# A change to a kernel

A Trainium2 kernel in raw Bass. Each change is traced through the code before it is run; then its result is given, and at the end why.

## The inputs

From the reference program:

~~~python
kernel_name = 'mk_metaformer_d2_conv_nhwc384_r4_db607d'
~~~

The reference program's inputs, by name, type and shape:

~~~text
x: float32 [16, 16, 16, 96]
L0_conv_qkv_w: float32 [288, 96]
L0_conv_qkv_b: float32 [288]
L0_conv_proj_w: float32 [96, 96]
L0_conv_proj_b: float32 [96]
L0_conv_logit_scale: float32 [12, 1, 1]
L0_conv_cpb_w1: float32 [128, 2]
L0_conv_cpb_b1: float32 [128]
L0_conv_cpb_w2: float32 [12, 128]
L0_ffn_W1: float32 [384, 96]
L0_ffn_b1: float32 [384]
L0_ffn_W2: float32 [96, 384]
L0_ffn_b2: float32 [96]
L1_conv_w_q: float32 [96, 96]
L1_conv_b_q: float32 [96]
L1_conv_w_off0: float32 [3, 3, 16, 96]
L1_conv_b_off0: float32 [96]
L1_conv_ln_g: float32 [96]
L1_conv_ln_b: float32 [96]
L1_conv_w_offp: float32 [16, 2]
L1_conv_w_k: float32 [96, 96]
L1_conv_b_k: float32 [96]
L1_conv_w_v: float32 [96, 96]
L1_conv_b_v: float32 [96]
L1_conv_w_o: float32 [96, 96]
L1_conv_b_o: float32 [96]
L1_ffn_gate_w: float32 [96, 4]
L1_ffn_gate_b: float32 [4]
L1_ffn_w1: float32 [4, 96, 384]
L1_ffn_b1: float32 [4, 384]
L1_ffn_w2: float32 [4, 384, 96]
L1_ffn_b2: float32 [4, 96]
~~~

## The kernel

This version passes the check below. Parts that the changes do not touch are left out, as marked.

~~~python
from contextlib import ExitStack
import concourse.bass as bass
from concourse import mybir
F32 = mybir.dt.float32
BF16 = mybir.dt.bfloat16
I32 = mybir.dt.int32
ALU = mybir.AluOpType
ACT = mybir.ActivationFunctionType
AX = mybir.AxisListType
RMAX = bass.bass_isa.ReduceOp.max
P = 128
IMAGES = 16
SIDE = 16
TOK = SIDE * SIDE
TILES = TOK // P
C = 96
HEADS = 12
HD = C // HEADS
PAIRS = HEADS // 2
SLOT = 64
SPLIT = 6 * HD
MASKROWS = 5
MAXCOL = SPLIT + MASKROWS
FULL = MAXCOL + 3
WIN = 64
# ... lines 26 to 33 left out
DG = 6
GC = C // DG
# ... lines 36 to 48 stand in the diff
        def sb(name, shape, dt=F32):
            return ctx.enter_context(nc.sbuf_tensor(name, shape, dt))
        ident = sb("ident", [P, P])
# ... lines 52 to 76 left out
        wkv = sb("wkv", [P, 2 * C])
        wo = sb("wo", [P, C])
        wg = sb("wg", [P, EXPERTS])
# ... lines 80 to 113 left out
        xraw = sb("xraw", [P, TILES, C])
        xin = sb("xin", [P, TILES, C])
        xres = sb("xres", [P, TILES, C])
# ... lines 117 to 119 left out
        b_xn = sb("b_xn", [P, TILES, C])
        f_xnt = sb("f_xnt", [P, TOK])
        b_xnt = sb("b_xnt", [P, TOK])
        xst = sb("xst", [P, TOK])
# ... lines 124 to 133 left out
        va = sb("va", [P, TILES, HEADS, 32])
        nm = sb("nm", [P, TILES, 2, PAIRS])
        nmr = sb("nmr", [P, TILES, 2, PAIRS])
        prob = sb("prob", [P, 4, 2, TOK])
        ot = sb("ot", [P, 3, TOK])
        rec = sb("rec", [P, TILES, HEADS])
        on = sb("on", [P, TILES, C])
        ont = sb("ont", [P, TOK])
        hb = sb("hb", [P, 3, MT, TOK])
        ycl = sb("ycl", [C, TOK])
        qpad = sb("qpad", [P, 3, SIDE + 2, SIDE])
        tn = sb("tn", [P, TILES, C])
        tnt = sb("tnt", [P, TOK])
        th = sb("th", [C, 2, TOK])
        hat = sb("hat", [C, 2, TOK])
        xz = sb("xz", [P, TILES, DG // 2, 2, 2 * GC])
# ... lines 150 to 155 stand in the diff
        eq = sb("eq", [P, TILES, EXPERTS, EXPERTS])
        acc = sb("acc", [P, TILES, C])
        ps = ctx.enter_context(nc.psum_tensor("ps", [P, 8, 512], F32))
        def bank_bf(b):
# ... lines 160 to 170 stand in the diff
            def __init__(self, name, n):
                self.sem = ctx.enter_context(nc.semaphore(name))
# ... lines 173 to 176 left out
        def signals(prefix, owner, **counts):
            for k, n in counts.items():
                made[prefix + k] = (Signal(prefix + k, n), owner)
        def plain_sem(name):
            return ctx.enter_context(nc.semaphore(name))
        weights_in = plain_sem("weights_in")
        bt_dma = plain_sem("bt_dma")
        bias_dma = plain_sem("bias_dma")
        setup_dve = plain_sem("setup_dve")
        setup_pool = plain_sem("setup_pool")
        setup_pe = plain_sem("setup_pe")
        setup_act = plain_sem("setup_act")
        gam = [plain_sem(f"gamma{n}") for n in range(2)]
        gam_all = [plain_sem(f"gamma_all{n}") for n in range(2)]
        gam_ready = [plain_sem(f"gamma_ready{n}") for n in range(2)]
        own_sems = {k: plain_sem(k) for k in ("dve_first", "dve_mid", "dve_last", "dve_sample", "pool_split")}
        signals("a_", "sp", x_in=48, x1_out=48)
        signals("a_", "dve", var=1, xn=1, qk=2, nm=2, prob=2, on=2, x1=1, var2=1, xn2=1, gm=1)
        signals("a_", "pool", rstd=1, va=1, split=1, rstd2=1)
        signals("a_", "act", xnt=1, sq=2, qkv_sb=2, v=1, copies=1, qt_sb=2, kt_sb=2, q2t_sb=2, exp=2, ot=1, ont=1,
                x2t_sb=1, y1_sb=1)
        signals("a_", "pe", xt=1, qkv=2, qt=2, kt=2, s=2, q2t=2, st=2, pv=1, otr=2, ontp=1, proj=1,
                x2t=1, y1=1)
# ... lines 200 to 212 stand in the diff
        def waits(eng, prefix, i):
            def w(name, k):
                sig = made[prefix + name][0]
                eng.wait_ge(sig.sem, sig.at(i, k))
            return w
# ... lines 218 to 221 left out
        settled = {k: plain_sem("settled_" + k) for k in ("sp", "pool", "pe")}
        def settle(eng, who):
            eng.sem_inc(settled[who], 1)
# ... lines 225 to 230 left out
        def run_pass(eng, order, behind, **parts):
            last = max(behind.values())
            def turn(j, there):
                turn_of(order, {c: p(j - behind[c]) for c, p in parts.items() if there(behind[c])})
            for j in range(1, last + 1):
                turn(j, lambda n: n < j)
            with eng.Fori(last + 1, IMAGES + 1) as j:
                turn(j, lambda n: True)
            for j in range(IMAGES + 1, IMAGES + last + 1):
                turn(j, lambda n: j - n <= IMAGES)
        def kept(i, k=0):
            return slots(i)[:, TILES * C * k:TILES * C * (k + 1)].rearrange("p (t c) -> p t c", c=C)
        def queries_keys(i):
            return slots(i)[:, TILES * C:3 * TILES * C].rearrange("p (n c) -> p n c", c=HD)
        def slots(i):
            return y1all[:, bass.ds(i - 1, 1)].rearrange("p a m n -> p (a m n)")
        class Own:
            def __init__(self, eng, sem):
                self.eng, self.sem, self.n = eng, own_sems[sem], 0
                eng.sem_clear(self.sem)
            def mark(self, ins):
                ins.then_inc(self.sem, 1)
                self.n += 1
                return self.n
            def wait(self, n):
                self.eng.wait_ge(self.sem, n)
            def link(self, ins):
                self.wait(self.mark(ins))
# ... lines 259 to 264 left out
        def _(sp):
            prime(sp, "sp")
            for t, name in loads:
                sp.dma_start(t[:], A[name]).then_inc(weights_in, 16)
            sp.wait_ge(setup_act, 2)
            sp.dma_start(bt_dram, bt_sb[:, :]).then_inc(bt_dma, 16)
            sp.wait_ge(bt_dma, 16)
            for rj in range(8):
                src = bass.AP(bt_dram.tensor, bt_dram.offset + rj * 15, [[1, 8], [REL, HEADS], [1, 7 * 15 + 8]])
                sp.dma_start(ebraw[rj * 8:rj * 8 + 8, :, 0:7 * 15 + 8], src).then_inc(bt_dma, 16)
            sp.wait_ge(setup_dve, DSETUP)
            sp.wait_ge(setup_pool, PZERO)
            for k in range(3):
                for t in range(TILES):
                    sp.dma_start(bias3[k:k + 1, :, t, :], bpart[:, k, 0:EXPERTS * C].rearrange("p (h n) -> p h n", h=2)).then_inc(bias_dma, 16)
                sp.dma_start(cbias3[k:k + 1, :], bpart[:, k, EXPERTS * C:]).then_inc(bias_dma, 16)
            cut = TOK - SHIFT * SIDE - P
            def shifted(i):
                base = (i - 1) * TOK
# ... lines 284 to 286 left out
            def project_a(i):
                w = waits(sp, "a_", i)
                w("xn", 0)
                settle(sp, "sp")
                for rows_, t, part in shifted(i):
                    sp.dma_start(xin[part, t, :], A["x"][rows_, :]).then_inc(S("a_x_in"), 16)
# ... lines 293 to 300 left out
            def finish_a(i):
                w = waits(sp, "a_", i)
# ... lines 303 to 305 left out
                settle(sp, "sp")
                for rows_, t, part in shifted(i):
                    sp.dma_start(x1_dram[rows_, :], xres[part, t, :]).then_inc(S("a_x1_out"), 16)
                for _ in range(ORDER_A.count("f") - 2):
                    yield
# ... lines 311 to 325 stand in the diff
                for axis in range(2):
                    sp.dma_start(hat_dram[axis].rearrange("r g q -> g r q"), hat[:, axis, :]).then_inc(S("c_hat_out"), 16)
                w("xst", 0)
# ... lines 329 to 346 stand in the diff
                    yield
            def experts_c(i):
                w = waits(sp, "c_", i)
                base = (i - 1) * TOK
                for _ in range(ORDER_C.count("e") - 1):
                    yield
                w("acc", 2)
# ... lines 354 to 360 stand in the diff
            g = nc.gpsimd
            prime(pool, "pool")
# ... lines 363 to 385 left out
            def power(half, ready):
                n = norms[half]
                g.tensor_tensor(n["rstd"][:], n["veps"][:], neghalf[:, 0:TILES], ALU.pow).then_inc(S(ready), 1)
            def values_in(w, values, ready):
                w("pv", 0)
                w("v", 1)
                settle(pool, "pool")
                g.tensor_copy(va[:, :, :, 0:HD], values).then_inc(ready, 1)
            def split(own, src, ready):
                st = stack[:].rearrange("p a t h c -> p (a t h) c")
# ... lines 396 to 406 left out
                g.tensor_copy(st[:, half[1], HD * 3:HD * 4], rs[:, half[1]]).then_inc(ready, 1)
# ... lines 408 to 423 left out
            def attend_a(i):
                values_in(waits(pool, "a_", i), v_new[:], S("a_va"))
# ... lines 426 to 435 left out
            run_pass(pool, ORDER_A, BEHIND_A, p=project_a, r=split_a, a=attend_a, f=finish_a)
            pool.wait_ge(gam[0], 1)
            g.partition_all_reduce(ggall[:, 0], gg[:, 0], P, RMAX).then_inc(gam_all[0], 1)
            pool.wait_ge(gam[1], 1)
# ... lines 440 to 447 stand in the diff
                w("var", 1)
                power("p", "c_rstd")
# ... lines 450 to 458 left out
                w("xst", 0)
                w("xn", 1)
                settle(pool, "pool")
                for odd in range(2):
                    ins = g.tensor_copy(xz[:, :, :, odd, GC * odd:GC * odd + GC],
# ... lines 464 to 500 stand in the diff
            v = nc.vector
            prime(dve, "dve")
# ... lines 503 to 525 left out
            for g in range(GROUPS):
                v.tensor_scalar(w1s[0:C, g1 * g:g1 * (g + 1)], w1[:, g1 * g:g1 * (g + 1)], wmean[0:C, 0, g:g + 1], None, ALU.subtract).then_inc(setup_dve, 1)
                v.tensor_scalar(w2s[:, :, gw * g:gw * (g + 1)], w2[:, :, gw * g:gw * (g + 1)], wmean[:, 1, g:g + 1], None, ALU.subtract).then_inc(setup_dve, 1)
# ... lines 529 to 538 left out
            def norm(half, own, srcs, eps, ready):
                n = norms[half]
                for t in range(TILES):
                    own.mark(v.bn_stats(n["stats"][:, t, :], srcs[t]))
                own.wait(own.n)
                for t in range(TILES):
                    own.mark(v.bn_aggr(n["mv"][:, t, :], n["stats"][:, t, :]))
                own.wait(own.n)
                v.tensor_scalar(n["veps"][:], n["mv"][:, :, 1], eps, None, ALU.add).then_inc(S(ready), 1)
            def normed(half, dst, srcs):
                n = norms[half]
                for t in range(TILES):
                    ins = v.tensor_scalar(dst[:, t, :], srcs[t], n["mv"][:, t, 0:1], n["rstd"][:, t:t + 1], ALU.subtract, ALU.mult)
                return ins
            def both(v_):
                return [v_[:, t, :] for t in range(TILES)]
            def negmax_parts(own, ts):
                part = lambda k: stack[:, 0, ts, :, MAXCOL + k].rearrange("p t (b a) -> p t a b", a=2)
# ... lines 557 to 642 left out
            def gammas(n, gm, qs):
# ... lines 644 to 650 left out
                v.tensor_copy(qs[:, 0:QIMG].rearrange("p (g n) -> p g n", n=GIMG),
                              gs[:, n].to_broadcast([P, GROUPS, GIMG])).then_inc(gam_ready[n], 1)
                dve.wait_ge(gam_ready[n], 1)
            dve.wait_ge(S("a_gm"), IMAGES + 1)
# ... lines 655 to 657 left out
            for n in range(QIMG + BLAG):
# ... lines 659 to 664 left out
                if n >= BLAG:
                    w("y2_sb", n - BLAG + 1)
                    v.tensor_reduce(gm2[0:C, n - BLAG:n - BLAG + 1], y2all[:, n - BLAG, :],
                                    AX.X, ALU.max, apply_absolute_value=True).then_inc(S("b_gm"), 1)
            dve.wait_ge(S("b_gm"), 2 * QIMG)
            gammas(1, gm2, qs2)
            def offsets_c(i):
                w = waits(dve, "c_", i)
# ... lines 673 to 675 left out
                v.tensor_scalar(ycl[:], ycl[:], -LIM, None, ALU.max).then_inc(S("c_ycl"), 1)
# ... lines 677 to 679 left out
                v.tensor_tensor(xin[:], xraw[:], tiles(0, C), ALU.add).then_inc(S("c_xadd"), 1)
# ... lines 681 to 686 left out
                normed("p", f_xn, both(xin)).then_inc(S("c_xn"), 1)
# ... lines 688 to 696 left out
                row = lambda x: x[:, :].rearrange("p (a c) -> p a c", a=1).to_broadcast([P, TILES, C])
                own.link(v.tensor_tensor(tn[:], tn[:], row(lng), ALU.mult))
                v.tensor_tensor(tn[:], tn[:], row(lnb), ALU.add).then_inc(S("c_cn"), 1)
# ... lines 700 to 702 left out
                w("hat_out", 0)
                w("tanh", 1)
                flat = lambda x: x[:].rearrange("p a n -> p (a n)")
                own.link(v.scalar_tensor_tensor(flat(th), flat(th), SIDE / 2.0, flat(posc), ALU.mult, ALU.add))
                own.link(v.scalar_tensor_tensor(flat(hat), flat(th), -1.0, flat(th), ALU.mult, ALU.min))
# ... lines 708 to 770 stand in the diff
                    mine = sc[:, t, :].to_broadcast([P, EXPERTS, EXPERTS])
                    own.mark(v.tensor_tensor(gt[:, t], other, mine, ALU.is_gt))
# ... lines 773 to 779 left out
                own.link(v.tensor_reduce(eq[:, :, :, 0], gt[:], AX.X, ALU.add))
                own.link(v.tensor_scalar(eq[:, :, :, 0], eq[:, :, :, 0], 1.5, None, ALU.is_lt))
                own.link(v.tensor_tensor(sc[:], sc[:], eq[:, :, :, 0], ALU.mult))
                yield
                own.link(v.tensor_reduce(scs[:], sc[:], AX.X, ALU.add))
# ... lines 785 to 791 stand in the diff
                        w("out", 0)
                    w("y", half + 1)
                    for e in range(2):
                        src = acc if half or e else xres
                        for t in range(TILES):
                            ins = v.scalar_tensor_tensor(acc[:, t, :], tiles(7, 2 * C)[:, t, C * e:C * e + C],
                                                         sc[:, t, 2 * half + e:2 * half + e + 1], src[:, t, :], ALU.mult, ALU.add)
                            if e == 0:
                                own.mark(ins)
                        if e == 0:
                            own.wait(own.n)
# ... lines 803 to 812 stand in the diff
            prime(act, "act")
# ... lines 814 to 838 left out
            def turned(w, sig, k, x, t, bank):
                w(sig, k)
                return a.copy(stackt[:, x, :, P * t:P * t + P], bank_bf(bank))
            def project_a(i):
# ... lines 843 to 845 left out
                a.copy(f_xnt[0:C, :], ps[0:C, 0, 0:TOK]).then_inc(S("a_xnt"), 1)
# ... lines 847 to 849 left out
                for t in range(TILES):
                    w("qkv", t + 1)
                    a.activation(sq[:, t].rearrange("p a h c -> p (a h c)"), ps[:, t, 0:2 * C], ACT.Square).then_inc(S("a_sq"), 1)
                    a.copy(qkv_sb[:, t, :], ps[:, t, 0:3 * C]).then_inc(S("a_qkv_sb"), 1)
                yield
                yield
            def split_a(i):
# ... lines 857 to 859 left out
                a.copy(v_new[:].rearrange("p t h c -> p t (h c)"), qkv_sb[:, :, 2 * C:3 * C]).then_inc(S("a_v"), 1)
# ... lines 861 to 865 left out
            def attend_a(i):
                w = waits(act, "a_", i)
                for t in range(TILES):
                    turned(w, "qt", t + 1, 0, t, 2 + 2 * t).then_inc(S("a_qt_sb"), 1)
                    turned(w, "kt", t + 1, 1, t, 3 + 2 * t).then_inc(S("a_kt_sb"), 1)
                yield
                yield
                for t in range(TILES):
                    turned(w, "q2t", t + 1, 0, t, 2 + 2 * t).then_inc(S("a_q2t_sb"), 1)
# ... lines 875 to 887 left out
            def finish_a(i):
# ... lines 889 to 891 left out
                a.copy(ont[0:C, :], ps[0:C, 6, 0:TOK]).then_inc(S("a_ont"), 1)
# ... lines 893 to 895 left out
                a.copy(b_xnt[0:C, :], ps[0:C, 6, 0:TOK]).then_inc(S("a_x2t_sb"), 1)
# ... lines 897 to 917 left out
            def offsets_c(i):
                w = waits(act, "c_", i)
# ... lines 920 to 922 left out
                a.copy(f_xnt[0:C, :], ps[0:C, 0, 0:TOK]).then_inc(S("c_xnt"), 1)
# ... lines 924 to 926 left out
                qc = ps[0:C, 0, 0:TOK].rearrange("p (r c) -> p r c", c=SIDE)
                a.copy(qpad[0:C, 0, 1:1 + SIDE, 1:SIDE], qc[:, :, 0:SIDE - 1])
                a.copy(qpad[0:C, 1, 1:1 + SIDE, :], qc)
                a.copy(qpad[0:C, 2, 1:1 + SIDE, 0:SIDE - 1], qc[:, :, 1:SIDE]).then_inc(S("c_qpad"), 1)
                a.copy(kept(i, 1), ps[:, 0, TOK:TOK + TILES * C].rearrange("p (t c) -> p t c", c=C)).then_inc(S("c_q_new"), 1)
# ... lines 932 to 939 left out
                a.copy(tnt[0:C, :], ps[0:C, 0, 0:TOK]).then_inc(S("c_tnt"), 1)
                yield
                w("offs", 1)
                a.activation(th[:].rearrange("p a n -> p (a n)"), ps[0:C, 0, :], ACT.Tanh).then_inc(S("c_tanh"), 1)
# ... lines 944 to 982 stand in the diff
                    a.activation(prob[:, u % 4].rearrange("p b n -> p (b n)"), ps[:, 4 + u % 2, :], ACT.Exp,
# ... lines 984 to 1006 stand in the diff
                        w("h1", 2 * e + k + 1)
                        a.activation(hb[:, e % 2].rearrange("p m n -> p (m n)")[:, 2 * TOK * k:2 * TOK * k + n_], ps[:, 6, 0:n_],
                                     ACT.Gelu).then_inc(S("c_h"), 1)
                        yield
# ... lines 1011 to 1017 stand in the diff
            prime(pe, "pe")
            def mm(o, l, r, start=True, stop=True):
                return m.matmul(o, l, r, start=start, stop=stop)
            def turn(bank, x, t):
                for b in range(PAIRS):
                    ins = m.transpose(bank_bf(bank)[:, b, :], stack[:, x, t].rearrange("p h c -> p (h c)")[:, P * b:P * b + P], identb[:])
                return ins
            def cols(t):
                return slice(P * t, P * t + P)
# ... lines 1027 to 1029 left out
            mm(ps[0:C, 0, 0:GROUPS], onesm[0:C, 0:C], wsum[0:C, :]).then_inc(setup_pe, 1)
            pe.wait_ge(setup_dve, 8)
            mm(ps[:, 0, 0:GROUPS], onesm[:, :], wsum[:, :]).then_inc(setup_pe, 1)
            mm(ps[:, 1, 0:REL], cpb_w1[:], table[:]).then_inc(setup_pe, 1)
            pe.wait_ge(setup_act, 1)
            mm(ps[0:HEADS, 2, 0:REL], cpb_w2[:], hid_t[:]).then_inc(setup_pe, 1)
# ... lines 1036 to 1045 left out
            def project_a(i):
# ... lines 1047 to 1055 left out
                for t in range(TILES):
                    mm(ps[:, t, 0:3 * C], f_xnt[:, cols(t)], wqkv[:]).then_inc(S("a_qkv"), 1)
# ... lines 1058 to 1062 left out
            def attend_a(i):
# ... lines 1064 to 1067 left out
                for t in range(TILES):
                    turn(2 + 2 * t, 0, t).then_inc(S("a_qt"), 1)
                    turn(3 + 2 * t, 1, t).then_inc(S("a_kt"), 1)
# ... lines 1071 to 1099 left out
                for t in range(TILES):
                    w("prob", t + 1)
                    settle(pe, "pe")
                    for h in range(HEADS):
                        for k in range(2):
                            at = (h % 2) * PAIRS * WIN + (h // 2) * WIN
                            to = (3 * t + h // 4) * WIN
# ... lines 1107 to 1149 left out
            def offsets_c(i):
                w = waits(pe, "c_", i)
# ... lines 1152 to 1164 left out
                mm(ps[0:C, 0, 0:TOK], wq[:], f_xnt[:]).then_inc(S("c_qc"), 1)
# ... lines 1166 to 1188 left out
                w("tnt", 1)
                for k in range(2):
                    ins = mm(ps[0:C, 0, TOK * k:TOK * k + TOK], woffp[:, k, :], tnt[:])
                ins.then_inc(S("c_offs"), 1)
# ... lines 1193 to 1281 stand in the diff
                for t in range(TILES):
                    for s in range(3):
# ... lines 1284 to 1321 stand in the diff
                        for k in range(MT):
                            ins = mm(tiles(7, 2 * C)[:, t, C * (e % 2):C * (e % 2) + C], hb[:, e % 2, k, cols(t)], we2[:, e, k, :],
# ... lines 1324 to 1330 left out
                for e in range(1, EXPERTS):
# ... lines 1332 to 1334 left out
                    yield
                    up(e, 1)
# ... lines 1337 to 1343 stand in the diff
    c["ident"] = np.eye(P, dtype=np.float32)
    perm = np.zeros((P, P), np.float32)
# ... lines 1346 to 1377 left out
def _layout(a):
    import numpy as np
    row = lambda v: np.asarray(v).reshape(1, -1)
# ... lines 1381 to 1398 left out
    w0 = np.asarray(a["L1_conv_w_off0"]).reshape(9, GC, C)
    wc = np.zeros((C, 9, C), w0.dtype)
    wp = np.asarray(a["L1_conv_w_offp"])
    wf = np.zeros((C, 2, C), wp.dtype)
# ... lines 1403 to 1410 stand in the diff
    L["wkv"] = full(np.concatenate([a["L1_conv_w_k"], a["L1_conv_w_v"]], 1),
                   np.concatenate([row(a["L1_conv_b_k"]), row(a["L1_conv_b_v"])], 1))
    L["wo"] = full(a["L1_conv_w_o"], row(a["L1_conv_b_o"]))
    L["wg"] = full(a["L1_ffn_gate_w"], row(a["L1_ffn_gate_b"]))
# ... lines 1415 to 1435 left out
~~~

## The check

Each version is built for the chip and then run in the instruction-level simulator with its race detector on. The run must end, and the outputs must be finite and agree with the reference within bounds. A version can fail by a data race, a semaphore race, a deadlock, NaN or inf, wrong values, a read of memory that it has not written, or a refusal by the build. The simulator fills memory that was never written with NaN and refuses most reads of bytes that still belong to an earlier tile.

## Change 1, to the kernel above

~~~diff
--- before.py
+++ after.py
@@ -36,13 +36,13 @@
 EXPERTS = 4
 REL = 15 * 15
 SHIFT = 4
-ORDER_A = "afafpfaafprfrarpp"
-ORDER_C = "eeeoeeosaeaasaseeeoaaeeeaooseoeaokokkeaeassaaooaaoaoao"
+ORDER_A = "apfaffapfrarpfapr"
+ORDER_C = "eeeeeeeeeeeeaaaaaaaaaaaakkkbbbbbbbbbsssssssssoooooooooooo"
 HBUFS = 3
 YBANKS = 4
 BLAG = 2
 BEHIND_A = dict(p=0, r=1, a=2, f=3)
-BEHIND_C = dict(o=0, s=1, k=2, a=3, e=4)
+BEHIND_C = dict(o=0, s=1, k=2, b=2, a=3, e=4)
 def build_program(nc, A, out):
     ctx = ExitStack()
     with ctx:
@@ -150,6 +150,7 @@
         haty = sb("haty", [P, TILES, DG, TOK])
         hatx = sb("hatx", [P, DG, TOK])
         sc = sb("sc", [P, TILES, EXPERTS])
+        gl = sb("gl", [P, TILES, EXPERTS])
         scm = sb("scm", [P, TILES])
         scs = sb("scs", [P, TILES])
         gt = sb("gt", [P, TILES, EXPERTS, EXPERTS])
@@ -160,11 +161,9 @@
             return ps[:, b, 0:384].bitcast(BF16).rearrange("p (a c) -> p a c", c=P)
         def tile_probs(t):
             return prob[:, 2 * t:2 * t + 2].rearrange("p a b c -> p (a b c)")[:, 0:HEADS * WIN]
-        def score_bank(n):
-            return 2 if n % 2 else 4
         def tiles(b, n):
             return ps[:, b, 0:TILES * n].rearrange("p (t c) -> p t c", c=n)
-        x1_dram = nc.dram_tensor("x1_scratch", [IMAGES * TOK, C], F32).ap()
+        x1_dram = nc.dram_tensor("x1_scratch", [(IMAGES + 1) * TOK, C], F32).ap()
         hat_dram = nc.dram_tensor("hat_scratch", [2, SIDE, DG, TOK], F32).ap()
         bt_dram = nc.dram_tensor("bt_scratch", [HEADS, REL], F32).ap()
         class Signal:
@@ -200,13 +199,13 @@
         signals("b_", "dve", cl=QIMG, gm=QIMG)
         signals("b_", "act", h=QIMG, y2_sb=QIMG)
         signals("b_", "pe", y2=QIMG)
-        signals("c_", "sp", x_in=16, hat_out=32, hat_in=48, out=16)
-        signals("c_", "dve", ycl=1, xadd=1, var=1, xn=1, cvar=1, cn=1, hat=1, mul=4, nm=12, parts=1,
+        signals("c_", "sp", x_in=16, hat_out=32, hat_in=96, out=16)
+        signals("c_", "dve", ycl=1, xadd=1, var=1, xn=1, cvar=1, cn=1, hat=1, mul=DG, nm=12, parts=1,
                 on=2, x3=1, var3=1, xn3=1, gsub=1, acc=2)
-        signals("c_", "pool", rstd=1, crstd=1, xz=1, pmul=2, va=1, split=1, rstd3=1)
-        signals("c_", "act", xnt=1, qpad=1, q_new=1, cg=1, tnt=1, tanh=1, xst_sb=1, k_sb=1, v=1,
+        signals("c_", "pool", rstd=1, crstd=1, xz=1, va=1, split=1, rstd3=1)
+        signals("c_", "act", xnt=1, qpad=1, q_new=1, cg=1, tnt=1, tanh=1, xst_sb=1, kv_sb=2,
                 copies=1, qt_sb=2, kt_sb=2, q2t_sb=2, exp=12, ot=3, ont=1, x3t_sb=1, gexp=1, h=8)
-        signals("c_", "pe", yt=1, xt=1, qc=1, q=1, conv=1, tt=1, offs=1, xst=1, kv=1,
+        signals("c_", "pe", yt=1, xt=1, qc=1, q=1, conv=1, tt=1, offs=1, xst=1, kv=2,
                 qt=2, kt=2, s=12, q2t=2, st=12, pv=12, otr=2, ontp=1, proj=1, x3t=1, gate=1, h1=8, y=2)
         def S(name):
             return made[name][0].sem
@@ -311,15 +310,14 @@
             run_pass(sp, ORDER_A, BEHIND_A, p=project_a, r=split_a, a=attend_a, f=finish_a)
             sp.wait_ge(S("a_x1_out"), (IMAGES + 1) * 48)
             sp.wait_ge(gam_ready[1], 1)
+            sp.dma_start(xraw[:, :, :], x1_dram[0:TOK, :].rearrange("(t p) c -> p t c", p=P)).then_inc(S("c_x_in"), 16)
             def offsets_c(i):
                 w = waits(sp, "c_", i)
-                base = (i - 1) * TOK
-                w("xadd", 0)
+                yield
+                w("xadd", 1)
                 settle(sp, "sp")
-                sp.dma_start(xraw[:, :, :], x1_dram[bass.ds(base, TOK), :].rearrange("(t p) c -> p t c", p=P)).then_inc(S("c_x_in"), 16)
-                yield
-                yield
-                for _ in range(ORDER_C.count("o") - 3):
+                sp.dma_start(xraw[:, :, :], x1_dram[bass.ds(i * TOK, TOK), :].rearrange("(t p) c -> p t c", p=P)).then_inc(S("c_x_in"), 16)
+                for _ in range(ORDER_C.count("o") - 2):
                     yield
                 w("hat", 1)
                 settle(sp, "sp")
@@ -329,18 +327,23 @@
                 settle(sp, "sp")
                 w("hat_out", 32)
                 settle(sp, "sp")
-                row = DG * TOK
-                src = bass.AP(hat_dram.tensor, hat_dram.offset + SIDE * row, [[0, SIDE // 2], [row, SIDE], [1, row]])
-                sp.dma_start(hatx[:].rearrange("p g q -> p (g q)"), src).then_inc(S("c_hat_in"), 16)
-                for t in range(TILES):
-                    src = bass.AP(hat_dram.tensor, hat_dram.offset + t * (SIDE // 2) * row, [[row, SIDE // 2], [0, SIDE], [1, row]])
-                    sp.dma_start(haty[:, t].rearrange("p g q -> p (g q)"), src).then_inc(S("c_hat_in"), 16)
+                row, part = DG * TOK, DG // 2 * TOK
+                for odd in range(2):
+                    gs_ = slice(odd * DG // 2, (odd + 1) * DG // 2)
+                    src = bass.AP(hat_dram.tensor, hat_dram.offset + SIDE * row + odd * part, [[0, SIDE // 2], [row, SIDE], [1, part]])
+                    sp.dma_start(hatx[:, gs_].rearrange("p g q -> p (g q)"), src).then_inc(S("c_hat_in"), 16)
+                    for t in range(TILES):
+                        src = bass.AP(hat_dram.tensor, hat_dram.offset + t * (SIDE // 2) * row + odd * part, [[row, SIDE // 2], [0, SIDE], [1, part]])
+                        sp.dma_start(haty[:, t, gs_].rearrange("p g q -> p (g q)"), src).then_inc(S("c_hat_in"), 16)
                 yield
             def sample_c(i):
                 for _ in range(ORDER_C.count("s")):
                     yield
             def split_c(i):
-                for _ in range(3):
+                for _ in range(ORDER_C.count("k")):
+                    yield
+            def scores_c(i):
+                for _ in range(ORDER_C.count("b")):
                     yield
             def attend_c(i):
                 for _ in range(ORDER_C.count("a")):
@@ -354,7 +357,7 @@
                 settle(sp, "sp")
                 sp.dma_start(out[bass.ds(base, TOK), :].rearrange("(t p) c -> p t c", p=P), acc[:, :, :]).then_inc(S("c_out"), 16)
                 yield
-            run_pass(sp, ORDER_C, BEHIND_C, o=offsets_c, s=sample_c, k=split_c, a=attend_c, e=experts_c)
+            run_pass(sp, ORDER_C, BEHIND_C, o=offsets_c, s=sample_c, k=split_c, b=scores_c, a=attend_c, e=experts_c)
             sp.wait_ge(S("c_out"), (IMAGES + 1) * 16)
         @block.gpsimd
         def _(pool):
@@ -440,8 +443,6 @@
             g.partition_all_reduce(ggall[:, 1], gg[:, 1], P, RMAX).then_inc(gam_all[1], 1)
             g.memset(stack[:, :, :, :, SPLIT:MAXCOL], 0.0).then_inc(setup_pool, 1)
             pool.wait_ge(setup_pool, PSETUP + 1)
-            def weights(g_):
-                return haty[:, :, g_, :], hatx[:, g_:g_ + 1, :].to_broadcast([P, TILES, TOK])
             def offsets_c(i):
                 w = waits(pool, "c_", i)
                 yield
@@ -464,37 +465,37 @@
                                         f_xn[:].rearrange("p t (b a k) -> p t b a k", a=2, k=GC)[:, :, :, odd, :])
                 ins.then_inc(S("c_xz"), 1)
                 yield
-                yield
             def sample_c(i):
-                w = waits(pool, "c_", i)
-                w("hat_in", 48)
-                for g_ in (1, 3):
-                    y, x = weights(g_)
-                    g.tensor_tensor(y, y, x, ALU.mult).then_inc(S("c_pmul"), 1)
-                    yield
-                for _ in range(ORDER_C.count("s") - 2):
+                for _ in range(ORDER_C.count("s")):
                     yield
             def split_c(i):
                 w = waits(pool, "c_", i)
                 own = Own(pool, "pool_split")
-                w("k_sb", 1)
+                w("kv_sb", 2)
                 w("q_new", 1)
                 w("q2t", 0)
                 settle(pool, "pool")
                 yield from split(own, queries_keys(i), S("c_split"))
                 yield
+            def scores_c(i):
+                for _ in range(ORDER_C.count("b")):
+                    yield
             def attend_c(i):
-                values_in(waits(pool, "c_", i), kept(i, 3).rearrange("p t (h c) -> p t h c", c=HD), S("c_va"))
-                for _ in range(16):
-                    yield
-            def experts_c(i):
                 w = waits(pool, "c_", i)
-                yield
+                w("pv", 0)
+                w("kv_sb", 2)
+                settle(pool, "pool")
+                g.tensor_copy(va[:, :, :, 0:HD], kept(i, 3).rearrange("p t (h c) -> p t h c", c=HD)).then_inc(S("c_va"), 1)
+                for _ in range(9):
+                    yield
                 w("var3", 1)
                 power("s", "c_rstd3")
-                for _ in range(15):
-                    yield
-            run_pass(pool, ORDER_C, BEHIND_C, o=offsets_c, s=sample_c, k=split_c, a=attend_c, e=experts_c)
+                for _ in range(ORDER_C.count("a") - 9):
+                    yield
+            def experts_c(i):
+                for _ in range(ORDER_C.count("e")):
+                    yield
+            run_pass(pool, ORDER_C, BEHIND_C, o=offsets_c, s=sample_c, k=split_c, b=scores_c, a=attend_c, e=experts_c)
         @block.vector
         def _(dve):
             import math
@@ -708,63 +709,66 @@
                 v.tensor_scalar(flat(hat), flat(hat), 1.0, 0.0, ALU.add, ALU.max).then_inc(S("c_hat"), 1)
                 yield
                 yield
-                yield
             def sample_c(i):
                 w = waits(dve, "c_", i)
-                w("hat_in", 48)
-                for g in (0, 2, 4, 5):
+                for g in range(DG):
+                    if g % 3 == 0:
+                        w("hat_in", 48 * (g // 3 + 1))
                     x = hatx[:, g:g + 1, :].to_broadcast([P, TILES, TOK])
                     v.tensor_tensor(haty[:, :, g, :], haty[:, :, g, :], x, ALU.mult).then_inc(S("c_mul"), 1)
                     yield
-                for _ in range(ORDER_C.count("s") - 4):
+                for _ in range(ORDER_C.count("s") - DG):
                     yield
             def split_c(i):
-                for _ in range(3):
-                    yield
-            def attend_c(i):
+                for _ in range(ORDER_C.count("k")):
+                    yield
+            def scores_c(i):
                 w = waits(dve, "c_", i)
                 own = Own(dve, "dve_mid")
+                yield
                 yield
                 for u in range(12):
                     t, pq, a = u // 6, u // 2 % 3, u % 2
                     w("s", u + 1)
-                    v.tensor_reduce(nm[:, t, a, 2 * pq:2 * pq + 2], ps[:, score_bank(u // 2) + a, :].rearrange("p (b n) -> p b n", n=TOK),
+                    v.tensor_reduce(nm[:, t, a, 2 * pq:2 * pq + 2], ps[:, 2 + a, :].rearrange("p (b n) -> p b n", n=TOK),
                                     AX.X, ALU.max, negate=True).then_inc(S("c_nm"), 1)
                     if a:
                         yield
                 w("nm", 12)
                 negmax_parts(own, slice(0, TILES)).then_inc(S("c_parts"), 1)
                 yield
-                for u in range(6):
-                    yield
-                yield
+            def attend_c(i):
+                w = waits(dve, "c_", i)
+                own = Own(dve, "dve_last")
+                for _ in range(7):
+                    yield
                 w("ontp", 0)
                 for t in range(TILES):
                     w("otr", t + 1)
                     divide(own, t, 4 + t).then_inc(S("c_on"), 1)
                 yield
+                yield
+                w("proj", 1)
+                w("acc", -1)
+                v.tensor_tensor(xres[:], kept(i), tiles(5, C), ALU.add).then_inc(S("c_x3"), 1)
+                w("x3", 1)
+                norm("s", own, both(xres), 1e-5, "c_var3")
+                yield
+                w("rstd3", 1)
+                normed("s", b_xn, both(xres)).then_inc(S("c_xn3"), 1)
+                yield
+                w("gate", 1)
+                own.link(v.tensor_copy(gl[:], tiles(5, EXPERTS)))
+                own.link(v.tensor_reduce(scm[:], gl[:], AX.X, ALU.max))
+                v.tensor_tensor(gl[:], gl[:], scm[:].to_broadcast([P, TILES, EXPERTS]), ALU.subtract).then_inc(S("c_gsub"), 1)
+                yield
             def experts_c(i):
                 w = waits(dve, "c_", i)
-                own = Own(dve, "dve_last")
-                yield
-                w("proj", 1)
-                w("acc", 0)
-                v.tensor_tensor(xres[:], kept(i), tiles(7, C), ALU.add).then_inc(S("c_x3"), 1)
-                w("x3", 1)
-                norm("s", own, both(xres), 1e-5, "c_var3")
-                yield
-                w("rstd3", 1)
-                normed("s", b_xn, both(xres)).then_inc(S("c_xn3"), 1)
-                yield
-                w("gate", 1)
-                own.link(v.tensor_copy(sc[:], tiles(7, EXPERTS)))
-                own.link(v.tensor_reduce(scm[:], sc[:], AX.X, ALU.max))
-                v.tensor_tensor(sc[:], sc[:], scm[:].to_broadcast([P, TILES, EXPERTS]), ALU.subtract).then_inc(S("c_gsub"), 1)
-                yield
+                own = Own(dve, "dve_first")
                 w("gexp", 1)
-                own.link(v.tensor_reduce(scs[:], sc[:], AX.X, ALU.add))
+                own.link(v.tensor_reduce(scs[:], gl[:], AX.X, ALU.add))
                 own.link(v.reciprocal(scs[:], scs[:]))
-                own.link(v.tensor_tensor(sc[:], sc[:], scs[:].to_broadcast([P, TILES, EXPERTS]), ALU.mult))
+                own.link(v.tensor_tensor(sc[:], gl[:], scs[:].to_broadcast([P, TILES, EXPERTS]), ALU.mult))
                 yield
                 for t in range(TILES):
                     other = sc[:, t:t + 1, :].to_broadcast([P, EXPERTS, EXPERTS])
@@ -785,7 +789,7 @@
                 own.link(v.tensor_scalar(scs[:], scs[:], 1e-9, None, ALU.add))
                 own.link(v.reciprocal(scs[:], scs[:]))
                 own.link(v.tensor_tensor(sc[:], sc[:], scs[:].to_broadcast([P, TILES, EXPERTS]), ALU.mult))
-                for _ in range(3):
+                for _ in range(4):
                     yield
                 for half in range(2):
                     if half == 0:
@@ -803,10 +807,10 @@
                     ins.then_inc(S("c_acc"), 1)
                     if half == 0:
                         w("acc", 1)
-                        for _ in range(5):
+                        for _ in range(ORDER_C.count("e") - 8):
                             yield
                 yield
-            run_pass(dve, ORDER_C, BEHIND_C, o=offsets_c, s=sample_c, k=split_c, a=attend_c, e=experts_c)
+            run_pass(dve, ORDER_C, BEHIND_C, o=offsets_c, s=sample_c, k=split_c, b=scores_c, a=attend_c, e=experts_c)
         @block.scalar
         def _(act):
             a = nc.scalar
@@ -944,39 +948,45 @@
                 yield
                 yield
                 yield
-                yield
             def sample_c(i):
                 w = waits(act, "c_", i)
-                for _ in range(ORDER_C.count("s") - 2):
+                for _ in range(7):
                     yield
                 w("xst", 1)
                 a.copy(xst[0:C, :], ps[0:C, 1, 0:TOK]).then_inc(S("c_xst_sb"), 1)
-                yield
-                w("kv", 1)
-                kv = tiles(1, 2 * C)
-                a.copy(kept(i, 2), kv[:, :, 0:C]).then_inc(S("c_k_sb"), 1)
-                a.copy(kept(i, 3), kv[:, :, C:2 * C]).then_inc(S("c_v"), 1)
-                yield
+                for t in range(TILES):
+                    w("kv", t + 1)
+                    a.copy(slots(i)[:, 2 * TILES * C:].rearrange("p (a t c) -> p t a c", a=2, c=C)[:, t],
+                           ps[:, 1, 0:2 * C].rearrange("p (a c) -> p a c", a=2)).then_inc(S("c_kv_sb"), 1)
+                    yield
             def split_c(i):
                 w = waits(act, "c_", i)
                 w("q2t", 0)
                 w("q_new", 1)
-                w("k_sb", 1)
+                w("kv_sb", 2)
                 copies(queries_keys(i), S("c_copies"))
-                for _ in range(3):
-                    yield
+                for _ in range(ORDER_C.count("k")):
+                    yield
+            def scores_c(i):
+                w = waits(act, "c_", i)
+                w("st", 0)
+                for t in range(TILES):
+                    turned(w, "qt", t + 1, 0, t, 2).then_inc(S("c_qt_sb"), 1)
+                    turned(w, "kt", t + 1, 1, t, 3).then_inc(S("c_kt_sb"), 1)
+                    yield
+                for _ in range(6):
+                    yield
+                for t in range(TILES):
+                    turned(w, "q2t", t + 1, 0, t, 2 + t).then_inc(S("c_q2t_sb"), 1)
+                yield
             def attend_c(i):
                 w = waits(act, "c_", i)
-                for t in range(TILES):
-                    turned(w, "qt", t + 1, 0, t, 2 + 2 * t).then_inc(S("c_qt_sb"), 1)
-                    turned(w, "kt", t + 1, 1, t, 3 + 2 * t).then_inc(S("c_kt_sb"), 1)
-                yield
-                for u in range(6):
-                    yield
-                for t in range(TILES):
-                    turned(w, "q2t", t + 1, 0, t, 2 + t).then_inc(S("c_q2t_sb"), 1)
-                yield
+                def values_out(s):
+                    w("pv", 4 * (s + 1))
+                    a.copy(ot[:, s, :], ps[:, 1, TOK:2 * TOK]).then_inc(S("c_ot"), 1)
                 for u in range(12):
+                    if u in (6, 10):
+                        values_out(u // 4 - 1)
                     w("st", u + 1)
                     if u >= 4:
                         w("pv", u - 3)
@@ -984,23 +994,22 @@
                                  scale=float(HD) ** -0.5).then_inc(S("c_exp"), 1)
                     if u % 2:
                         yield
-                for s in range(3):
-                    w("pv", (8, 8, 12)[s])
-                    a.copy(ot[:, s, :], ps[:, 2 + s // 2, TOK * (s % 2):TOK * (s % 2) + TOK]).then_inc(S("c_ot"), 1)
-                yield
+                values_out(2)
+                yield
+                yield
+                w("ontp", 1)
+                a.copy(ont[0:C, :], ps[0:C, 4, 0:TOK]).then_inc(S("c_ont"), 1)
+                yield
+                yield
+                w("x3t", 1)
+                w("h1", 0)
+                a.copy(b_xnt[0:C, :], ps[0:C, 4, 0:TOK]).then_inc(S("c_x3t_sb"), 1)
+                yield
+                w("gsub", 1)
+                a.activation(gl[:], gl[:], ACT.Exp).then_inc(S("c_gexp"), 1)
                 yield
             def experts_c(i):
                 w = waits(act, "c_", i)
-                w("ontp", 1)
-                a.copy(ont[0:C, :], ps[0:C, 6, 0:TOK]).then_inc(S("c_ont"), 1)
-                yield
-                yield
-                yield
-                w("x3t", 1)
-                a.copy(b_xnt[0:C, :], ps[0:C, 6, 0:TOK]).then_inc(S("c_x3t_sb"), 1)
-                w("gsub", 1)
-                a.activation(sc[:], sc[:], ACT.Exp).then_inc(S("c_gexp"), 1)
-                yield
                 for e in range(EXPERTS):
                     for k in range(2):
                         n_ = (2, 1)[k] * TOK
@@ -1011,7 +1020,7 @@
                         if e and k == 0:
                             yield
                 yield
-            run_pass(act, ORDER_C, BEHIND_C, o=offsets_c, s=sample_c, k=split_c, a=attend_c, e=experts_c)
+            run_pass(act, ORDER_C, BEHIND_C, o=offsets_c, s=sample_c, k=split_c, b=scores_c, a=attend_c, e=experts_c)
         @block.tensor
         def _(pe):
             m = nc.tensor
@@ -1193,89 +1202,95 @@
                 yield
                 yield
                 yield
-                yield
             def sample_c(i):
                 w = waits(pe, "c_", i)
-                yield
-                yield
-                yield
-                w("v", 0)
+                for _ in range(3):
+                    yield
+                w("kv_sb", 0)
                 w("xz", 1)
                 for odd in range(2):
-                    w("mul", (3, 4)[odd])
-                    if odd:
-                        w("pmul", 2)
+                    w("mul", 3 * (odd + 1))
                     settle(pe, "pe")
                     for t in range(TILES):
                         for b in range(DG // 2):
-                            ins = mm(ps[32 * b:32 * b + 32, 1, 0:TOK], xz[:, t, b, odd, :], haty[:, t, 2 * b + odd, :],
+                            ins = mm(ps[32 * b:32 * b + 32, 1, 0:TOK], xz[:, t, b, odd, :], haty[:, t, DG // 2 * odd + b, :],
                                      t == 0 and odd == 0, t == TILES - 1 and odd == 1)
                     if odd == 0:
-                        yield
+                        for _ in range(3):
+                            yield
                 ins.then_inc(S("c_xst"), 1)
                 yield
                 w("xst_sb", 1)
                 for t in range(TILES):
-                    ins = mm(tiles(1, 2 * C)[:, t, :], xst[:, cols(t)], wkv[:])
-                ins.then_inc(S("c_kv"), 1)
-                yield
+                    if t:
+                        w("kv_sb", t)
+                    mm(ps[:, 1, 0:2 * C], xst[:, cols(t)], wkv[:]).then_inc(S("c_kv"), 1)
+                    yield
             def split_c(i):
-                for _ in range(3):
-                    yield
-            def attend_c(i):
+                for _ in range(ORDER_C.count("k")):
+                    yield
+            def scores_c(i):
                 w = waits(pe, "c_", i)
                 w("split", 1)
                 w("copies", 1)
-                w("ot", 0)
-                w("on", 0)
-                for t in range(TILES):
-                    turn(2 + 2 * t, 0, t).then_inc(S("c_qt"), 1)
-                    turn(3 + 2 * t, 1, t).then_inc(S("c_kt"), 1)
-                yield
+                w("q2t_sb", 0)
+                for t in range(TILES):
+                    if t:
+                        w("qt_sb", t)
+                        w("kt_sb", t)
+                        settle(pe, "pe")
+                    turn(2, 0, t).then_inc(S("c_qt"), 1)
+                    turn(3, 1, t).then_inc(S("c_kt"), 1)
+                    yield
                 w("qt_sb", 2)
                 w("kt_sb", 2)
+                settle(pe, "pe")
                 for n in range(6):
                     t, pq = n // 3, n % 3
-                    if n >= 2:
-                        w("nm", 2 * (n - 1))
-                    for b in range(2):
-                        for a in range(2):
-                            r = slice(SLOT * a, SLOT * a + SPLIT)
-                            ins = mm(ps[:, score_bank(n) + a, TOK * b:TOK * b + TOK],
+                    for a in range(2):
+                        if n:
+                            w("nm", 2 * (n - 1) + a + 1)
+                        r = slice(SLOT * a, SLOT * a + SPLIT)
+                        for b in range(2):
+                            ins = mm(ps[:, 2 + a, TOK * b:TOK * b + TOK],
                                      stackt[r, 0, 2 * pq + b, cols(t)], stackt[r, 1, 2 * pq + b, :])
-                            if b:
-                                ins.then_inc(S("c_s"), 1)
+                        ins.then_inc(S("c_s"), 1)
                     yield
                 w("parts", 1)
                 for t in range(TILES):
                     turn(2 + t, 0, t).then_inc(S("c_q2t"), 1)
                 yield
-                w("q2t_sb", 2)
-                w("va", 1)
+            def attend_c(i):
+                w = waits(pe, "c_", i)
                 def values(n):
                     pq, k = n // 2, n % 2
+                    if k == 0:
+                        w("ot", pq)
+                    w("exp", 2 * n + 2)
+                    settle(pe, "pe")
                     for b in range(2):
                         for a in range(2):
                             h = 2 * b + a
-                            ins = mm(ps[32 * h:32 * h + 32, 2 + pq // 2, TOK * (pq % 2):TOK * (pq % 2) + TOK],
+                            ins = mm(ps[32 * h:32 * h + 32, 1, TOK:2 * TOK],
                                      va[:, k, 4 * pq + h, :], prob[:, (2 * n + a) % 4, b, :], k == 0, k == 1)
                             if b:
                                 ins.then_inc(S("c_pv"), 1)
+                w("q2t_sb", 2)
+                w("gsub", 0)
+                w("va", 1)
                 for n in range(6):
                     pq, k = n // 2, n % 2
-                    if n >= 1:
-                        w("exp", 2 * n)
-                    for b in range(2):
-                        for a in range(2):
-                            r = slice(SLOT * a, SLOT * a + FULL)
+                    for a in range(2):
+                        if n:
+                            w("exp", 2 * (n - 1) + a + 1)
+                        r = slice(SLOT * a, SLOT * a + FULL)
+                        for b in range(2):
                             ins = mm(ps[:, 4 + a, TOK * b:TOK * b + TOK],
                                      stackt[r, 1, 2 * pq + b, cols(k)], stackt[r, 0, 2 * pq + b, :])
-                            if b:
-                                ins.then_inc(S("c_st"), 1)
-                    if n >= 1:
+                        ins.then_inc(S("c_st"), 1)
+                    if n:
                         values(n - 1)
                     yield
-                w("exp", 12)
                 values(5)
                 yield
                 w("ot", 3)
@@ -1284,38 +1299,38 @@
                         ins = m.transpose(ps[:, 4 + t, cols(s)], ot[:, s, cols(t)], ident[:])
                     ins.then_inc(S("c_otr"), 1)
                 yield
+                w("on", 2)
+                for t in range(TILES):
+                    ins = m.transpose(ps[0:C, 4, cols(t)], on[:, t, :], ident[:])
+                ins.then_inc(S("c_ontp"), 1)
+                yield
+                w("ont", 1)
+                for t in range(TILES):
+                    ins = mm(tiles(5, C)[:, t, :], ont[:, cols(t)], wo[:])
+                ins.then_inc(S("c_proj"), 1)
+                yield
+                w("xn3", 1)
+                for t in range(TILES):
+                    ins = m.transpose(ps[0:C, 4, cols(t)], b_xn[:, t, :], ident[:])
+                ins.then_inc(S("c_x3t"), 1)
+                yield
+                w("x3t_sb", 1)
+                for t in range(TILES):
+                    ins = mm(tiles(5, EXPERTS)[:, t, :], b_xnt[:, cols(t)], wg[:])
+                ins.then_inc(S("c_gate"), 1)
+                yield
             def experts_c(i):
                 w = waits(pe, "c_", i)
-                w("acc", 0)
-                w("on", 2)
-                for t in range(TILES):
-                    ins = m.transpose(ps[0:C, 6, cols(t)], on[:, t, :], ident[:])
-                ins.then_inc(S("c_ontp"), 1)
-                yield
-                w("ont", 1)
-                for t in range(TILES):
-                    ins = mm(tiles(7, C)[:, t, :], ont[:, cols(t)], wo[:])
-                ins.then_inc(S("c_proj"), 1)
-                yield
-                w("xn3", 1)
-                for t in range(TILES):
-                    ins = m.transpose(ps[0:C, 6, cols(t)], b_xn[:, t, :], ident[:])
-                ins.then_inc(S("c_x3t"), 1)
-                yield
-                w("x3t_sb", 1)
-                for t in range(TILES):
-                    ins = mm(tiles(7, EXPERTS)[:, t, :], b_xnt[:, cols(t)], wg[:])
-                ins.then_inc(S("c_gate"), 1)
-                yield
                 def up(e, k):
-                    if e or k:
-                        w("h", 2 * e + k)
+                    if e == 0 and k == 0:
+                        w("x3t_sb", 1)
+                    w("h", 2 * e + k)
                     for m_ in (0, 1) if k == 0 else (2,):
                         ins = mm(ps[:, 6, TOK * (m_ % 2):TOK * (m_ % 2) + TOK], we1[:, e, cols(m_)], b_xnt[:])
                     ins.then_inc(S("c_h1"), 1)
                 def down(e):
                     if e % 2 == 0:
-                        w(*(("gsub", 1), ("acc", 1))[e // 2])
+                        w("acc", e // 2)
                         mm(ps[:, 7, 0:TILES * 2 * C], onesb[:], bias3[:, e // 2].rearrange("p t n -> p (t n)"), True, False)
                     w("h", 2 * e + 2)
                     for t in range(TILES):
@@ -1337,7 +1352,7 @@
                     yield
                 down(EXPERTS - 1)
                 yield
-            run_pass(pe, ORDER_C, BEHIND_C, o=offsets_c, s=sample_c, k=split_c, a=attend_c, e=experts_c)
+            run_pass(pe, ORDER_C, BEHIND_C, o=offsets_c, s=sample_c, k=split_c, b=scores_c, a=attend_c, e=experts_c)
 def _constants():
     import numpy as np
     c = {}
@@ -1403,8 +1418,10 @@
     for g in range(DG):
         s = slice(GC * g, GC * g + GC)
         wc[s, :, s] = w0[:, :, s].transpose(1, 0, 2)
-        wf[s, 0, s] = np.broadcast_to(wp[:, 0:1], (GC, SIDE))
-        wf[s, 1, s] = np.broadcast_to(wp[:, 1:2], (GC, SIDE))
+        place = g % 2 * (DG // 2) + g // 2
+        to = slice(SIDE * place, SIDE * place + SIDE)
+        wf[s, 0, to] = np.broadcast_to(wp[:, 0:1], (GC, SIDE))
+        wf[s, 1, to] = np.broadcast_to(wp[:, 1:2], (GC, SIDE))
     L["wconv"], L["woffp"] = full(wc), full(wf)
     L["lng"] = np.ascontiguousarray(np.broadcast_to(row(a["L1_conv_ln_g"]), (P, C)))
     L["lnb"] = np.ascontiguousarray(np.broadcast_to(row(a["L1_conv_ln_b"]), (P, C)))
~~~

### Trace

1. The hunks in order.
 - Orders: `ORDER_A` is permuted. `ORDER_C` becomes contiguous runs, with a new part `b` at lag 2.
 - New `gl`. `score_bank` is dropped. `x1_dram` grows to 17 images.
 - Signals: `hat_in` 96, `mul` 6, `kv_sb` and `kv` 2; `pmul`, `k_sb` and `v` are gone.
 - SP: `xraw` is prefetched one image ahead, and the `hatx`/`haty` loads are split into six DMAs.
 - Pool: its multiplies go; `va` and `rstd3` sit in attend.
 - DVE: all six products, new `scores_c`, norm and gate moved to attend, `dve_first` used by experts.
 - ACT: `kv_sb` per tile, `values_out` from bank 1, `ont` and `x3t` from bank 4.
 - PE: scores in banks 2 and 3, values in bank 1 upper half, proj and gate in bank 5.
 - Layout: `woffp` columns are permuted.

2. Turn counts. New `ORDER_C` has e 12, a 12, k 3, b 9, s 9, o 12. PE attend yields 6+1+1+4 = 12. ACT attend: 6+2+2+1+1 = 12. DVE attend: 7+2+3 = 12. Pool attend: 9+3 = 12. PE scores: 2+6+1 = 9; DVE scores: 2+6+1 = 9; ACT scores: 2+6+1 = 9. PE sample: 3+3+1+2 = 9. ACT sample: 7+2 = 9. `ORDER_A` still has a 5, p 4, f 5, r 3. The old e count was 16 and every experts part loses four, the four gate steps having moved out. The counts agree.

3. Can the phases deadlock? Every engine walks e(j-4), a(j-3), k(j-2), b(j-2), s(j-1), o(j). `x3t_sb(i)` waits `h1,0`, which is PE experts(i-1), earlier in the same turn. `split(i)` waits `q2t,0`, from the previous turn. SP's `w("xst",0)` in o(i) needs s(i-1), earlier in turn i. No wait points backwards.

4. The attend handshake by hand. n=0 gives st 1,2. n=1 waits exp 1,2, gives st 3,4, and values(0) gives pv 1,2. n=2 gives st 5,6 and pv 3,4. ACT u=4,5 need pv 1,2. n=3 waits exp 5,6, then values(2) waits `ot` 1. ACT issues `values_out(0)` at u=6 after pv 4, so that is met. values(4) waits `ot` 2, issued at u=10 after pv 8, which values(3) gave. values(5) needs exp 12, and `values_out(2)` needs pv 12. It runs to the end.

5. Bank 1: do values clear xst or kv? The s run is contiguous, so the xst group opens and closes with no other PE write in bank 1. kv t=1 waits `kv_sb,1`. values(0) of the next turn waits an exp that ACT executes after its kv copies, and ACT is strict FIFO. The sample writes come after `ot,3`, which PE waited on before otr. Ordered.

6. Banks 2 and 3: PE opens with `q2t_sb,0`. The second turn pair waits `qt_sb,1` and `kt_sb,1`. Score n≥1 waits nm 2(n-1)+a+1, exactly the reader of bank 2+a. q2t waits `parts`, itself after nm 12.

7. Banks 4 to 7: st(i) waits `gsub,0`, after the linked `gl` copy out of bank 5, and the gate matmul already waited `x3t_sb` for bank 4. otr follows exp 12. ontp follows `on,2`, proj follows `ont`, and gate follows `xn3`, hence the x3 read of bank 5. Bank 6: `w("h",0)` covers image i-1. Bank 7: `w("acc",0)`, then `w("acc",1)`. All closed.

8. `gl` is written by DVE, exponentiated by ACT, read in experts through linked operations, and rewritten by attend(i+1) later on DVE. `xres` with `acc,-1` needs only the first half of image i-1, the only half that reads `xres`. `dve_first` is cleared by experts and presumably by offsets in left-out lines; the runs are disjoint and the visible marks are waited for.

9. Group mapping: `place = g % 2 * 3 + g // 2` sends 0,2,4 to 0,1,2 and 1,3,5 to 3,4,5. PE reads `haty[:, t, 3*odd + b]` against `xz[..b, odd]`, group 2b+odd. The values match. The `kv` copy writes (a t c): k at offset 2·192 and v at 3·192, total 768. That fits the slot.

10. Now `hat_in`. SP issues, with no wait between them, for odd=0: `hatx[:, 0:3]` and `haty[:, t, 0:3]` for t=0,1; for odd=1: the same three for groups 3 to 5. All six do `.then_inc(S("c_hat_in"), 16)`, total 96. DVE does `w("hat_in", 48 * (g // 3 + 1))`: for g=0 it waits for 48 of this image's increments while all six DMAs may be in flight. Does anything make those 48 come from the first three? They sit on one SP queue, but the Trainium skill (DMA: Bandwidth & Descriptors) says completion is not FIFO per issuing engine, and that a count over DMAs sharing a semaphore can be filled by a later DMA's early increments. For image 1 the count can reach 48 above its base through parts of DMAs 4 to 6 while `haty[:, 1, 0:3]` has not landed. The multiply would then read those bytes as well. The base code waited for the full 48 of three DMAs, and `hat_out` waits for its full 32. The suspicion stands: different increments can meet this wait.

11. The prefetch. `x1_dram[bass.ds(i * TOK, TOK)]` at i=16 reads rows 4096 to 4351. The writes in finish_a use `base = (i - 1) * TOK`, visible up to image 16, ending at row 4095. So the seventeenth block is in bounds but never written, and it is copied into `xraw`. No compute consumes it. It is a second fault if the simulator objects to a DMA source that was never written, and it comes only in the last o turn. The `xadd,1` wait orders the overwrite of `xraw`, and the first explicit load follows `a_x1_out` complete.

12. Weighing. Compute-engine handshakes, banks and values hold. Two places remain: the partial `hat_in` wait from image 1 on, and the unwritten tail read at image 16. The first is met much earlier, on every image, and is a wait that increments of unordered DMAs can meet. The forecast is a semaphore race on `c_hat_in`; a pass would need same-queue DMAs to count as ordered and the unused tail read to be tolerated.

Verdict before the run: it fails with a semaphore race (chance of passing: 32 in 100).

### Result

The version failed with a semaphore race.

~~~text
SemaphoreRace: DVE (I-1389) waits for semaphore $167 c_hat_in >= 144, which can be met by SP (I-213) (incremented it to 112), SP (I-214) (incremented it to 128), SP (I-215) (incremented it to 144) and also by SP (I-216) (incremented it to 160), SP (I-217) (incremented it to 176), SP (I-218) (incremented it to 192): on hardware the wait may pass after either.
~~~

## Trying a fix

Step 10 found it: the wait for 144, which is 96 plus 48, is meant for I-213 to I-215, but I-216 to I-218 (up to 192) can fill it. Each half's three DMAs need their own semaphore, so that the early start on groups 0 to 2 remains.

~~~diff
--- before.py
+++ after.py
@@ -200,5 +200,5 @@
         signals("b_", "act", h=QIMG, y2_sb=QIMG)
         signals("b_", "pe", y2=QIMG)
-        signals("c_", "sp", x_in=16, hat_out=32, hat_in=96, out=16)
+        signals("c_", "sp", x_in=16, hat_out=32, hat_in=48, hat_odd=48, out=16)
         signals("c_", "dve", ycl=1, xadd=1, var=1, xn=1, cvar=1, cn=1, hat=1, mul=DG, nm=12, parts=1,
                 on=2, x3=1, var3=1, xn3=1, gsub=1, acc=2)
@@ -332,8 +332,8 @@
                     gs_ = slice(odd * DG // 2, (odd + 1) * DG // 2)
                     src = bass.AP(hat_dram.tensor, hat_dram.offset + SIDE * row + odd * part, [[0, SIDE // 2], [row, SIDE], [1, part]])
-                    sp.dma_start(hatx[:, gs_].rearrange("p g q -> p (g q)"), src).then_inc(S("c_hat_in"), 16)
+                    sp.dma_start(hatx[:, gs_].rearrange("p g q -> p (g q)"), src).then_inc(S(("c_hat_in", "c_hat_odd")[odd]), 16)
                     for t in range(TILES):
                         src = bass.AP(hat_dram.tensor, hat_dram.offset + t * (SIDE // 2) * row + odd * part, [[row, SIDE // 2], [0, SIDE], [1, part]])
-                        sp.dma_start(haty[:, t, gs_].rearrange("p g q -> p (g q)"), src).then_inc(S("c_hat_in"), 16)
+                        sp.dma_start(haty[:, t, gs_].rearrange("p g q -> p (g q)"), src).then_inc(S(("c_hat_in", "c_hat_odd")[odd]), 16)
                 yield
             def sample_c(i):
@@ -714,5 +714,5 @@
                 for g in range(DG):
                     if g % 3 == 0:
-                        w("hat_in", 48 * (g // 3 + 1))
+                        w(("hat_in", "hat_odd")[g // 3], 48)
                     x = hatx[:, g:g + 1, :].to_broadcast([P, TILES, TOK])
                     v.tensor_tensor(haty[:, :, g, :], haty[:, :, g, :], x, ALU.mult).then_inc(S("c_mul"), 1)
~~~

Each wait now asks for all 48 increments of its own three DMAs, and the next image's DMAs follow `c_hat`, which DVE signals after both waits. The one added semaphore is fewer than the change removed with `pmul`, `k_sb` and `v` less `kv_sb`. What remains is the prefetch at image 16, which reads rows of `x1_dram` that no visible line writes, and any fault in the new handshakes that the first one hid. A pass is somewhat likelier than not. Chance of passing: 70 in 100.

The patched version produced NaN or inf.

~~~text
NonfiniteError: x1_scratch has 24576 nan elements, 100%
~~~

### A second try, on top of the first

The run shows the first fault gone: no race on `c_hat_in` is reported, and another fault that it hid now shows. The message counts 24576 NaN elements in `x1_scratch`, 100% of the data read. That is 256 rows of 96, one image block. Step 11 named it: the prefetch `x1_dram[bass.ds(i * TOK, TOK)]` at i=16 reads rows 4096 to 4351, while the stores of part a end at row 4095. The change enlarged `x1_dram` to `IMAGES + 1` blocks without filling the last. The loop body is common to the images, so with the loop as it stands the last read stays, and this repair gives it finite data. One copy of 256 rows of `A["x"]` into that block, waited for on its own semaphore before the run, keeps the prefetch whole.

~~~diff
--- before.py
+++ after.py
@@ -182,4 +182,5 @@
         bt_dma = plain_sem("bt_dma")
         bias_dma = plain_sem("bias_dma")
+        tail_dma = plain_sem("tail_dma")
         setup_dve = plain_sem("setup_dve")
         setup_pool = plain_sem("setup_pool")
@@ -311,4 +312,6 @@
             sp.wait_ge(S("a_x1_out"), (IMAGES + 1) * 48)
             sp.wait_ge(gam_ready[1], 1)
+            sp.dma_start(x1_dram[IMAGES * TOK:(IMAGES + 1) * TOK, :], A["x"][0:TOK, :]).then_inc(tail_dma, 16)
+            sp.wait_ge(tail_dma, 16)
             sp.dma_start(xraw[:, :, :], x1_dram[0:TOK, :].rearrange("(t p) c -> p t c", p=P)).then_inc(S("c_x_in"), 16)
             def offsets_c(i):
~~~

The seventeenth block now holds input rows before any prefetch is issued, and the wait for 16 covers the only DMA on `tail_dma`. No compute uses the image read from it, so the outputs are unchanged. The copy adds one semaphore, which with `hat_odd` equals the two net that the change freed. The form of the DRAM to DRAM copy is a small risk, and a wrong value in the new handshakes could still show. A pass is likely. Chance of passing: 85 in 100.

The patched version passed the check.

The run confirms the two patches together: neither the race nor the NaN report remains. It was not run on a chip. The first patch removes the race, and the second gives the last read written rows; since nothing uses those rows, the second patch answers the check and changes no output. The early start on groups 0 to 2 and the prefetch stay. The price is two semaphores, one copy of 256 rows and one wait on SP before the first prefetch. That the stores of part a "end at row 4095" leaned on left-out lines 284 to 286 of `shifted`.

## Why change 1 failed

A partial count over several DMAs that may be in flight together does not prove which of them has landed. Where the wait counts increments of DMAs that may be in flight, as here, an increment that it does not count is safe only when it is ordered after the wait or after the increments that the wait counts, and nothing ordered those of I-216 to I-218 so. The message states this as different increments meeting one wait. Before the change, DVE waited for all 48 increments of the three DMAs of an image, so no other DMA could fill the count.

The second fault falls under another rule, one of the check: a DMA source has to be written even when nothing uses the copy. Before the change, the read of each image was of its own block, `base = (i - 1) * TOK`, so it never left the 16 written ones.

A chip could be harmed by the first (not run). By the rule for k in the Trainium skill (DMA: Bandwidth & Descriptors), a source whose slowest dim is `SIDE // 2` = 8, if carried as printed, uses 8 engines. The sequencer then posts 8 at once per DMA, so six DMAs give 48 with no data landed, and the multiply could read stale `hatx` or `haty`. The unwritten rows reach no output.

The trace in hindsight. The forecast was right. Step 10 decided it, with six DMAs on one semaphore and the DMA page's rule. The result settles step 12's doubt whether queue order would count: for this wait it does not. Step 11's second fault was real too: the first try's run stopped on it, so the checker does object to the unused tail read, and the patched version fills those rows. Step 8 guessed at left-out lines with "presumably by offsets".

To carry over. When one batch of unordered DMAs on one semaphore is split so that a consumer starts on part of it, check whether each partial wait could be met by increments of the later DMAs; a wait for the full total, a semaphore per part, or issuing the later part only after the first has landed or after the partial wait has passed, makes the wait sound. When a load is moved one image ahead, check what its last turn reads.
